# Attention phase: order of the GpSimd prologue (first-step rotary work and the LayerNorm rstd computations)

A Trainium2 kernel in raw Bass, reviewed for correctness before it was run.

## The reference

~~~python
import numpy as np
import jax
import jax.numpy as jnp
def _softmax(x, axis=-1):
    return jax.nn.softmax(x, axis=axis)
def _gelu(x):
    return jax.nn.gelu(x, approximate=True)
def _silu(x):
    return jax.nn.silu(x)
def _sigmoid(x):
    return jax.nn.sigmoid(x)
def _layernorm(x, axis=-1, eps=1e-05):
    m = jnp.mean(x, axis=axis, keepdims=True)
    v = jnp.var(x, axis=axis, keepdims=True)
    return (x - m) / jnp.sqrt(v + eps)
def _scatter_add(tgt, idx, src, axis=0):
    return tgt.at[idx].add(src)
def _segment_sum(src, seg, n):
    return jax.ops.segment_sum(src, seg, n)
kernel_name = 'mk_macaron_d1_jaxref_r8_adf06d'
def setup_inputs(seed: int=0):
    np.random.seed(seed)
    _w = jnp.asarray
    def _L0_attn_setup():
        import jax, jax.numpy as jnp
        import numpy as np
        HIDDEN = 256
        NUM_HEADS = 16
        NUM_KV_HEADS = 4
        HEAD_DIM = 128
        ROPE_BASE = 10000.0
        def apply_rope(x):
            B, H, S, D = x.shape
            half = D // 2
            inv_freq = 1.0 / ROPE_BASE ** (jnp.arange(half, dtype=jnp.float32) / half)
            ang = jnp.arange(S, dtype=jnp.float32)[:, None] * inv_freq[None, :]
            cos = jnp.cos(ang).astype(x.dtype)
            sin = jnp.sin(ang).astype(x.dtype)
            x1, x2 = (x[..., :half], x[..., half:])
            return jnp.concatenate([x1 * cos - x2 * sin, x1 * sin + x2 * cos], axis=-1)
        key = jax.random.key(seed)
        ks = jax.random.split(key, 6)
        B, S = (2, 256)
        sd = 1.0 / np.sqrt(HIDDEN)
        x = jax.random.normal(ks[0], (B, S, HIDDEN), dtype=jnp.float32)
        wq = jax.random.normal(ks[1], (NUM_HEADS * HEAD_DIM, HIDDEN), dtype=jnp.float32) * sd
        wk = jax.random.normal(ks[2], (NUM_KV_HEADS * HEAD_DIM, HIDDEN), dtype=jnp.float32) * sd
        wv = jax.random.normal(ks[3], (NUM_KV_HEADS * HEAD_DIM, HIDDEN), dtype=jnp.float32) * sd
        wo = jax.random.normal(ks[4], (HIDDEN, NUM_HEADS * HEAD_DIM), dtype=jnp.float32) * sd
        key_weights = jnp.ones((NUM_HEADS,), dtype=jnp.float32)
        return {'x': x, 'wq': wq, 'wk': wk, 'wv': wv, 'wo': wo, 'key_weights': key_weights}
    _L0_attn_in = _L0_attn_setup()
    def _L0_ffn_setup():
        import jax, jax.numpy as jnp
        import numpy as np
        TOP_K = 2
        EPS = 1e-06
        key = jax.random.key(seed)
        ks = jax.random.split(key, 5)
        B, S, D, E = (4, 256, 256, 8)
        sd = 1.0 / np.sqrt(D)
        return {'x': jax.random.normal(ks[0], (B, S, D), jnp.float32), 'router_w': jax.random.normal(ks[1], (D, E), jnp.float32) * sd, 'router_b': jnp.zeros((E,), jnp.float32), 'expert_w': jax.random.normal(ks[2], (E, D, D), jnp.float32) * sd, 'expert_b': jnp.zeros((E, D), jnp.float32), 'proj_w': jax.random.normal(ks[3], (D, D), jnp.float32) * sd, 'proj_b': jnp.zeros((D,), jnp.float32), 'norm_w': jnp.ones((D,), jnp.float32)}
    _L0_ffn_in = _L0_ffn_setup()
    _d = {'L0_attn_x': _L0_attn_in['x'], 'L0_attn_wq': _L0_attn_in['wq'], 'L0_attn_wk': _L0_attn_in['wk'], 'L0_attn_wv': _L0_attn_in['wv'], 'L0_attn_wo': _L0_attn_in['wo'], 'L0_attn_key_weights': _L0_attn_in['key_weights'], 'L0_ffn_router_w': _L0_ffn_in['router_w'], 'L0_ffn_router_b': _L0_ffn_in['router_b'], 'L0_ffn_expert_w': _L0_ffn_in['expert_w'], 'L0_ffn_expert_b': _L0_ffn_in['expert_b'], 'L0_ffn_proj_w': _L0_ffn_in['proj_w'], 'L0_ffn_proj_b': _L0_ffn_in['proj_b'], 'L0_ffn_norm_w': _L0_ffn_in['norm_w']}
    _x0 = _d['L0_attn_x']
    _d['L0_attn_x'] = jax.random.normal(jax.random.fold_in(jax.random.key(seed), 1), (4, 512, 256), dtype=_x0.dtype)
    del _x0
    return _d
def reference(L0_attn_x, L0_attn_wq, L0_attn_wk, L0_attn_wv, L0_attn_wo, L0_attn_key_weights, L0_ffn_router_w, L0_ffn_router_b, L0_ffn_expert_w, L0_ffn_expert_b, L0_ffn_proj_w, L0_ffn_proj_b, L0_ffn_norm_w):
    def _L0_attn_ref(x, wq, wk, wv, wo, key_weights):
        import jax, jax.numpy as jnp
        import numpy as np
        HIDDEN = 256
        NUM_HEADS = 16
        NUM_KV_HEADS = 4
        HEAD_DIM = 128
        ROPE_BASE = 10000.0
        def apply_rope(x):
            B, H, S, D = x.shape
            half = D // 2
            inv_freq = 1.0 / ROPE_BASE ** (jnp.arange(half, dtype=jnp.float32) / half)
            ang = jnp.arange(S, dtype=jnp.float32)[:, None] * inv_freq[None, :]
            cos = jnp.cos(ang).astype(x.dtype)
            sin = jnp.sin(ang).astype(x.dtype)
            x1, x2 = (x[..., :half], x[..., half:])
            return jnp.concatenate([x1 * cos - x2 * sin, x1 * sin + x2 * cos], axis=-1)
        B, S, _ = x.shape
        g = NUM_HEADS // NUM_KV_HEADS
        scale = HEAD_DIM ** (-0.5)
        q = (x @ wq.T).reshape(B, S, NUM_HEADS, HEAD_DIM).transpose(0, 2, 1, 3)
        k = (x @ wk.T).reshape(B, S, NUM_KV_HEADS, HEAD_DIM).transpose(0, 2, 1, 3)
        v = (x @ wv.T).reshape(B, S, NUM_KV_HEADS, HEAD_DIM).transpose(0, 2, 1, 3)
        q = apply_rope(q)
        k = apply_rope(k)
        k = jnp.repeat(k, g, axis=1)
        v = jnp.repeat(v, g, axis=1)
        k = k * key_weights[None, :, None, None]
        scores = jnp.einsum('bhqd,bhkd->bhqk', q, k) * scale
        causal = jnp.triu(jnp.ones((S, S), dtype=bool), k=1)
        scores = jnp.where(causal, -jnp.inf, scores)
        attn = jax.nn.softmax(scores, axis=-1)
        out = jnp.einsum('bhqk,bhkd->bhqd', attn, v)
        out = out.transpose(0, 2, 1, 3).reshape(B, S, NUM_HEADS * HEAD_DIM)
        return out @ wo.T
    def _L0_ffn_ref(x, router_w, router_b, expert_w, expert_b, proj_w, proj_b, norm_w):
        import jax, jax.numpy as jnp
        import numpy as np
        TOP_K = 2
        EPS = 1e-06
        B, S, D = x.shape
        E = router_b.shape[0]
        logits = jnp.einsum('bsd,de->bse', x, router_w) + router_b
        topk_vals, topk_idx = jax.lax.top_k(logits, TOP_K)
        topk_w = jax.nn.softmax(topk_vals, axis=-1)
        full_w = jnp.sum(jax.nn.one_hot(topk_idx, E, dtype=x.dtype) * topk_w[..., None], axis=-2)
        xf = x.reshape(-1, D)
        h = jnp.einsum('td,edf->etf', xf, expert_w) + expert_b[:, None, :]
        expert_out = jax.nn.silu(h)
        combined = jnp.einsum('etf,te->tf', expert_out, full_w.reshape(-1, E)).reshape(B, S, D)
        out = jnp.einsum('bsd,df->bsf', combined, proj_w) + proj_b
        y = x + out
        rms = jnp.sqrt(jnp.mean(y * y, axis=-1, keepdims=True) + EPS)
        return norm_w * (y / rms)
    x = L0_attn_x
    x = x + 0.5 * _L0_ffn_ref(_layernorm(x, axis=-1), L0_ffn_router_w, L0_ffn_router_b, L0_ffn_expert_w, L0_ffn_expert_b, L0_ffn_proj_w, L0_ffn_proj_b, L0_ffn_norm_w)
    x = x + _L0_attn_ref(_layernorm(x, axis=-1), L0_attn_wq, L0_attn_wk, L0_attn_wv, L0_attn_wo, L0_attn_key_weights)
    x = x + 0.5 * _L0_ffn_ref(_layernorm(x, axis=-1), L0_ffn_router_w, L0_ffn_router_b, L0_ffn_expert_w, L0_ffn_expert_b, L0_ffn_proj_w, L0_ffn_proj_b, L0_ffn_norm_w)
    return x
_drawn_inputs = setup_inputs
def setup_inputs(seed=0):
    import zlib
    import numpy as np
    out = dict(_drawn_inputs(seed))
    spreads = {'L0_attn_key_weights': (1.0, 0.2),
     'L0_ffn_router_b': (0.0, 0.1),
     'L0_ffn_expert_b': (0.0, 0.271),
     'L0_ffn_proj_b': (0.0, 0.1),
     'L0_ffn_norm_w': (1.0, 0.2)}
    factors = {}
    for name, (base, spread) in spreads.items():
        noise = np.random.default_rng([zlib.crc32(name.encode()), seed]).standard_normal(out[name].shape)
        drawn = base * np.exp(spread * noise) if base else spread * noise
        out[name] = jnp.asarray(drawn.astype(out[name].dtype))
    for name, factor in factors.items():
        out[name] = (out[name] * factor).astype(out[name].dtype)
    return out
~~~

## The kernel before

This version passed the check below.

Parts that the change does not touch are left out, as marked.

~~~python
from contextlib import ExitStack
import numpy as np
import concourse.bass as bass
from concourse import mybir
F32 = mybir.dt.float32
F32R = mybir.dt.float32r
U32 = mybir.dt.uint32
ALU = mybir.AluOpType
ACT = mybir.ActivationFunctionType
P = 128
D = 256
C = D // P
BATCH, SEQ = 4, 512
TOKENS = BATCH * SEQ
TILES = TOKENS // P
BT = SEQ // P
HEADS, KV, HD = 16, 4, 128
G = HEADS // KV
NR = G + 1
E = 8
LN_EPS = 1e-5
RMS_EPS = 1e-6
QKV = (G + 2) * HD
GW = C * QKV + G * D
COLS = C * E + C * D + E * C
ROWS = 2 * D + 2 * E + HEADS
BIG = 1e30
ROPE_BASE = 10000.0
# ... lines 29 to 34 left out
def ffn_phase(nc, tag, d, shared, step_sems, passed, first, split, out):
    x, ident, z, zh, zl, e_raw, wa_hi, wa_lo, cosT, sinT, ga, gb, gc, vT = shared
    raw_done, vt_done, wb_in, swap_in = step_sems
    with ExitStack() as ctx:
        def sb(name, shape, dt=F32):
            return ctx.enter_context(nc.sbuf_tensor(f"{tag}_{name}", shape, dt))
        def ps(name, shape):
            return ctx.enter_context(nc.psum_tensor(f"{tag}_{name}", shape, F32))
        def sem(name):
            return ctx.enter_context(nc.semaphore(f"{tag}_{name}"))
# ... lines 45 to 100 left out
        RING = len(ex_ps)
# ... lines 102 to 104 left out
        SUMS = (1, 2, 3, 5, 7)
        ACC = C * len(SUMS)
        PAIRS = C * 2
        GATE = 20
        LAST = BATCH - 1
# ... lines 110 to 170 left out
        def _(pool):
# ... lines 172 to 175 left out
            pool.tensor_tensor(warm[:, 1], warm[:, 0], mhalf[:], ALU.pow).then_inc(half_set, 1)
            def rstd(j):
                pool.wait_ge(ln_var, j - J0 + 1)
                pool.tensor_tensor(rs[:], ve[:], mhalf[:], ALU.pow).then_inc(rstd_done, 1)
# ... lines 180 to 198 left out
            def body(i, prev, more):
                if more or first:
                    rstd(i + 1)
                if prev:
                    inverse_rms(i - 1)
# ... lines 204 to 222 left out
            if first:
                rstd(0)
            pool.wait_ge(rows_in, 16)
            residual(0)
# ... lines 227 to 230 left out
            if first:
                rstd(BATCH + 1)
            for u in range(2):
                pool.wait_ge(rms, LAST + u + 1)
# ... lines 235 to 599 left out
                    expert(i, 0)
                    logits_back(i)
                    expert(i, 1)
                else:
                    expert(i, 0)
                    pe.wait_ge(r_split, 3)
                    router(i)
                    expert(i, 1)
                    logits_back(i)
                if prev:
                    expert(i, 2)
                weights_T(i)
                if prev:
                    project(i - 1)
                else:
                    pe.wait_ge(pick_done, 1)
                select(i, 0, prev)
                if not prev:
                    expert(i, 2)
                expert(i, 3)
                select(i, 1, prev)
                if more or first:
                    transpose_z(i + 1)
                select(i, 2, prev)
                expert(i, 4)
                select(i, 3, prev)
                expert(i, 5)
                select(i, 4, prev)
                expert(i, 6)
                select(i, 5, prev)
                select(i, 6, prev)
                expert(i, 7)
                select(i, 7, prev)
            if first:
                pe.wait_ge(ident_in, 16)
                transpose_z(0)
                pe.wait_ge(r_split, 3)
            body(0, False, True)
            pe.wait_ge(p_split, 1)
            with pe.Fori(1, LAST) as i:
                body(i, True, True)
            body(LAST, True, False)
            if first:
                pe.wait_ge(wa_in, 32)
                pe.wait_ge(zlo_done, C * (BATCH + 1))
                step_project(0)
                step_project(1)
            project(LAST)
            if first:
                transpose_z(BATCH + 1)
                pe.wait_ge(wb_in, 32)
                for k in range(2, NR + 1):
                    step_project(k)
def attention_phase(nc, d, shared, step_sems, passed, split):
    x, ident, z, zh, zl, _, wa_hi, wa_lo, cosT, sinT, ga, gb, gc, vT = shared
    raw_done, vt_done, wb_in, swap_in = step_sems
    wb, raw, swap = step_buffers(ga, gb, gc)
    with ExitStack() as ctx:
        def sb(name, shape, dt=F32):
            return ctx.enter_context(nc.sbuf_tensor(f"at_{name}", shape, dt))
        def ps(name, shape):
            return ctx.enter_context(nc.psum_tensor(f"at_{name}", shape, F32))
        def sem(name):
            return ctx.enter_context(nc.semaphore(f"at_{name}"))
        STEPS = KV * BATCH
        OFF = [P * (i * (i + 1) // 2) for i in range(BT)]
        TRI = OFF[-1] + BT * P
        QT = (3, 2, 0, 1)
        FILL = (((0, 0, 4 * P),), ((1, 0, 3 * P), (3, 3 * P, P)), ((2, 0, 2 * P),))
        NF = len(FILL)
        FCOL, FLEN = (0, SEQ, 2 * SEQ), (SEQ, SEQ, 2 * P)
        mask = sb("mask", [P, SEQ])
        st, mv, ve, rs = sb("st", [P, BT, 6]), sb("mv", [P, 3, BT, 2]), sb("ve", [P, 3, BT]), sb("rs", [P, 3, BT])
        mhalf, warm = sb("mhalf", [P, BT]), sb("warm", [P, BT])
        wa = (wa_hi, wa_lo)
        wo = [sb(f"wo{n}", [P, G, D], F32R) for n in range(2)]
        rot = [sb(f"rot{n}", [P, SEQ]) for n in range(2)]
        kh, kl = sb("kh", [P, 2, SEQ], F32R), sb("kl", [P, 2, SEQ], F32R)
        qh, ql = sb("qh", [P, G, SEQ], F32R), sb("ql", [P, G, SEQ], F32R)
        vh, vl = sb("vh", [P, BT, HD], F32R), sb("vl", [P, BT, HD], F32R)
        sm = [sb(f"sm{n}", [P, TRI]) for n in range(2)]
        pr = [sb(f"pr{n}", [P, TRI]) for n in range(2)]
        low, tot, inv = ([sb(f"{n}{k}", [P, BT]) for k in range(2)] for n in ("low", "tot", "inv"))
        pth = [sb(f"pth{n}", [P, TRI], F32R) for n in range(2)]
        ptl = [sb(f"ptl{n}", [P, TRI], F32R) for n in range(2)]
        oh, ol = sb("oh", [P, G, SEQ], F32R), sb("ol", [P, G, SEQ], F32R)
        pj = [ps(f"pj{n}", [P, SEQ]) for n in range(2)]
        sc = [ps(f"sc{n}", [P, SEQ]) for n in range(3)]
        pt = [ps(f"pt{n}", [P, SEQ]) for n in range(2)]
        o_ps = ps("o", [P, SEQ])
        PLACE = {3: (0, 0), 2: (1, 0), 0: (1, 3 * P), 1: (2, 0)}
        mask_in, wa_in, wo_in = (sem(n) for n in ("mask_in", "wa_in", "wo_in"))
        ln_stats, ln_aggr, ln_var, rstd_done, z_done = (sem(n) for n in ("ln_stats", "ln_aggr", "ln_var", "rstd_done", "z_done"))
        half_set = sem("half_set")
        tz_done, zhi_done, zlo_done = (sem(n) for n in ("tz_done", "zhi_done", "zlo_done"))
        pj_ready, sc_ready, pt_ready, o_ready = (sem(n) for n in ("pj_ready", "sc_ready", "pt_ready", "o_ready"))
        qh_done, vh_done, vl_done = (sem(n) for n in ("qh_done", "vh_done", "vl_done"))
        ex_done, hi_done, lo_done, oh_done, ol_done = (sem(n) for n in ("ex_done", "hi_done", "lo_done", "oh_done", "ol_done"))
        mx_done, inv_done, nm_done, xu_done = (sem(n) for n in ("mx_done", "inv_done", "nm_done", "xu_done"))
        sin_done, sum_done, ql_done, early = (sem(n) for n in ("sin_done", "sum_done", "ql_done", "early"))
        NORMS = ((0, BATCH - 2, pj), (1, BATCH - 1, pj), (2, 0, sc[:2]))
        EARLY = 3
        WA0 = 32
        LO0 = 2
        OL0 = 1
        K, Q0, V, Q1, VT, Q2, Q3 = range(7)
        BANK = {K: 0, Q0: 1, V: 0, Q1: 1, VT: 0, Q2: 1, Q3: 1}
        OUT_BANK = (1, 0)
        QFILL = (K, Q0, Q1, Q2, Q3)
        NEXT = (Q1, V, "W0", "W1", Q2, Q3, "K", "Q0", VT)
        BEFORE = 3
        FULL, BASE = len(NEXT), BEFORE + len(NEXT) - 2
        TAIL = BASE + FULL * (STEPS - 3)
        def proj_fill(t, k):
            if isinstance(t, int) and t == 0:
                return BEFORE
            if k in (K, Q0):
                if isinstance(t, int) and t < 3:
                    return 1 + k if t == 1 else BEFORE + 5 + k
                return BASE + FULL * (t - 3) + 7 + k
            if isinstance(t, int) and t == 1:
                return BEFORE + 1 + [Q1, V, Q2, Q3, None, None, VT].index(k)
            if isinstance(t, int) and t == STEPS - 1 and k == VT:
                return TAIL + FULL - 2
            return BASE + FULL * (t - 2) + 1 + NEXT.index(k)
        def out_fill(s, u):
            if isinstance(s, int) and s >= STEPS - 2:
                return TAIL + FULL - 2 + 2 * (s - (STEPS - 2)) + u + 1
            return BASE + FULL * s + 3 + u
        block = ctx.enter_context(nc.Block())
        @block.sync
        def _(sp):
            def load_proj(g, to, cols, done):
                for n in range(2):
                    src = split[bass.ds(g, 1), n, :, 0:C * QKV].rearrange("o p (c n) -> (o p) c n", c=C)
                    sp.dma_start(to[n][:, :, :].bitcast(F32), src[:, :, cols]).then_inc(done, 16)
            def load_wo(g):
                for n in range(2):
                    sp.dma_start(wo[n][:].rearrange("p h n -> p (h n)").bitcast(F32),
                                 split[bass.ds(g, 1), n, :, C * QKV:GW].rearrange("o p n -> (o p) n")).then_inc(wo_in, 16)
            FIRST, LATER = slice(0, 2 * HD), slice(2 * HD, QKV)
            def swaps(s, new_wo=None, new_proj=None):
                for r in range(NR):
                    sp.wait_ge(raw_done, NR * s + r + 1).then_inc(passed, 1)
                    sp.dma_start(swap[r][0:HD // 2, :], raw[r][HD // 2:HD, :]).then_inc(swap_in[r], 16)
                    sp.dma_start(swap[r][HD // 2:HD, :], raw[r][0:HD // 2, :]).then_inc(swap_in[r], 16)
                    if r == 1 and new_proj is not None:
                        load_proj(new_proj, wa, FIRST, wa_in)
                    if r == 3 and new_wo is not None:
                        load_wo(new_wo)
                    if r == NR - 1 and new_proj is not None:
                        load_proj(new_proj, wb, LATER, wb_in)
            sp.dma_start(mask[:], d["mask"]).then_inc(mask_in, 16)
            load_wo(0)
            with sp.Fori(1, BATCH - 1) as s:
                swaps(s)
            swaps(BATCH - 1, new_proj=1)
            with sp.Fori(1, KV - 1) as g:
                swaps(BATCH * g)
                swaps(BATCH * g + 1, new_wo=g)
                swaps(BATCH * g + 2)
                swaps(BATCH * g + 3, new_proj=g + 1)
            last = BATCH * (KV - 1)
            swaps(last)
            swaps(last + 1, new_wo=KV - 1)
            with sp.Fori(last + 2, STEPS) as s:
                swaps(s)
        @block.gpsimd
        def _(pool):
            def rest(s, r):
                pool.wait_ge(qh_done, NR * s + r + 1)
                to, lead = ((kl, kh) if r == 0 else (ql, qh))
                k = bass.ds(s % 2, 1) if r == 0 else slice(r - 1, r)
                pool.tensor_tensor(to[:, k, :], rot[r % 2][:].unsqueeze(1), lead[:, k, :].bitcast(F32),
                                   ALU.subtract).then_inc(ql_done, 1)
            def rotate(s, r):
                if r >= 2:
                    pool.wait_ge(ql_done, NR * s + r - 1)
                elif not (isinstance(s, int) and s == 0):
                    pool.wait_ge(ql_done, NR * s)
                pool.wait_ge(raw_done, NR * s + r + 1)
                pool.tensor_tensor(rot[r % 2][:], raw[r], cosT[:], ALU.mult)
                pool.wait_ge(swap_in[r], 32 * s + 32)
                pool.tensor_tensor(swap[r], swap[r], sinT[:], ALU.mult).then_inc(sin_done, 1)
                pool.wait_ge(sin_done, NR * s + r + 1)
                if isinstance(s, int) and s == 0 and r == EARLY:
                    pool.wait_ge(qh_done, EARLY)
                pool.tensor_tensor(rot[r % 2][:], rot[r % 2][:], swap[r], ALU.add).then_inc(sum_done, 1)
            def rstd(k):
                pool.wait_ge(ln_var, k + 1)
                pool.tensor_tensor(rs[:, k], ve[:, k], mhalf[:], ALU.pow).then_inc(rstd_done, 1)
            def rope(s):
                rotate(s, 0)
                for r in range(1, NR):
                    rest(s, r - 1)
                    rotate(s, r)
            pool.memset(mhalf[:], -0.5).then_inc(half_set, 1)
            pool.wait_ge(half_set, 1)
            pool.sem_inc(sin_done, EARLY)
            rotate(0, EARLY)
            rstd(0)
            rstd(1)
            for r in range(EARLY + 1, NR):
                rest(0, r - 1)
                rotate(0, r)
            with pool.Fori(1, STEPS) as s:
                rest(s - 1, NR - 1)
                rope(s)
            rest(STEPS - 1, NR - 1)
            rstd(2)
        @block.vector
        def _(dve):
            dve.sem_inc(wa_in, WA0)
            dve.sem_inc(lo_done, LO0)
            dve.sem_inc(ol_done, OL0)
            def norm_stats(k, b, banks):
                if k == 2:
                    dve.wait_ge(xu_done, 2 * (STEPS - BATCH + b + 1))
                for t in range(BT):
                    dve.bn_stats(st[:, t, :], x[:, b * BT + t, :]).then_inc(ln_stats, 1)
                dve.wait_ge(ln_stats, k * BT + BT)
                for t in range(BT):
                    dve.bn_aggr(mv[:, k, t, :], st[:, t, :]).then_inc(ln_aggr, 1)
                dve.wait_ge(ln_aggr, k * BT + BT)
                dve.tensor_scalar(ve[:, k], mv[:, k, :, 1], LN_EPS, None, ALU.add).then_inc(ln_var, 1)
            def norm_rows(k, b, banks):
                dve.wait_ge(rstd_done, k + 1)
                if k == 1:
                    dve.wait_ge(tz_done, C)
                for t in range(BT):
                    dve.tensor_scalar(z[:, t, :], x[:, b * BT + t, :], mv[:, k, t, 0:1], rs[:, k, t:t + 1],
                                      ALU.subtract, ALU.mult).then_inc(z_done, 1)
            def z_rest(k, b, banks):
                for c in range(C):
                    dve.wait_ge(zhi_done, C * k + c + 1)
                    to = slice(b * SEQ, (b + 1) * SEQ)
                    dve.tensor_tensor(zl[:, c, to], banks[c][:], zh[:, c, to].bitcast(F32), ALU.subtract).then_inc(zlo_done, 1)
            def mask_min(n, h):
                for k, i in enumerate(QT):
                    bank, col = PLACE[i]
                    if k == 0 and not (isinstance(n, int) and n < 2):
                        dve.wait_ge(ex_done, BT * (n - 1)).then_inc(passed, 1)
                    if col == 0:
                        dve.wait_ge(sc_ready, 3 * n + bank + 1).then_inc(passed, 1)
                    w = (i + 1) * P
                    dve.tensor_tensor_reduce(out=sm[h % 2][:, OFF[i]:OFF[i] + w], in0=sc[bank][:, col:col + w],
                                             in1=mask[:, SEQ - w:SEQ], scale=1.0, scalar=3e38, op0=ALU.add, op1=ALU.min,
                                             accum_out=low[h % 2][:, i:i + 1]).then_inc(mx_done, 1)
            def normalise(n, h):
                dve.wait_ge(ex_done, BT * n + BT)
                dve.reciprocal(inv[h % 2][:], tot[h % 2][:]).then_inc(inv_done, 1)
                dve.wait_ge(inv_done, n + 1)
                for i in range(BT):
                    a = pr[h % 2][:, OFF[i]:OFF[i] + (i + 1) * P]
                    dve.tensor_scalar(a, a, inv[h % 2][:, i:i + 1], None, ALU.mult).then_inc(nm_done, 1)
            def prob_rest(n, h, k):
                dve.wait_ge(hi_done, NF * n + k + 1)
                cols = slice(FCOL[k], FCOL[k] + FLEN[k])
                dve.tensor_tensor(ptl[h % 2][:, cols], pt[(NF * h + k) % 2][:, 0:FLEN[k]], pth[h % 2][:, cols].bitcast(F32),
                                  ALU.subtract).then_inc(lo_done, 1)
            def out_rest(n, h):
                dve.wait_ge(oh_done, n + 1)
                dve.tensor_tensor(ol[:, h, :], o_ps[:], oh[:, h, :].bitcast(F32), ALU.subtract).then_inc(ol_done, 1)
            def value_rest(s):
                dve.wait_ge(vh_done, s + 1)
                dve.tensor_tensor(vl[:].rearrange("p t d -> p (t d)"), pj[BANK[VT]][:],
                                  vh[:].rearrange("p t d -> p (t d)").bitcast(F32), ALU.subtract).then_inc(vl_done, 1)
            def add_output(s, part=0):
                for u in range(2):
                    dve.wait_ge(pj_ready, out_fill(s, u) + 2 * part)
                    xb = x[:, bass.ds((s % BATCH) * BT + 2 * u, 2), :]
                    dve.tensor_tensor(xb, pj[OUT_BANK[u]][:].rearrange("p (t d) -> p t d", t=2), xb, ALU.add).then_inc(xu_done, 1)
            def step(s, first, last):
                for h in range(G):
                    n = G * s + h
                    h1, h2 = (h + 1) % G, (h + 2) % G
                    more1, more2 = not last or h + 1 < G, not last or h + 2 < G
                    if more2:
                        mask_min(n + 2, h2)
                    if more1:
                        prob_rest(n + 1, h1, 0)
                        prob_rest(n + 1, h1, 1)
                    if first and h == 0:
                        norm_rows(*NORMS[0])
                    if more2:
                        normalise(n + 2, h2)
                    if h == 0 and not first:
                        add_output(s - 1)
                    if h == G - 1 and last:
                        add_output(s)
                    out_rest(n, h)
                    if h == G - 1 and not last:
                        value_rest(s + 1)
                    if more1:
                        prob_rest(n + 1, h1, 2)
                    if first and h < 2:
                        z_rest(*NORMS[h])
                        if h == 0:
                            norm_rows(*NORMS[1])
                    if last and h == 1:
                        norm_stats(*NORMS[2])
                        norm_rows(*NORMS[2])
                    if last and h == 2:
                        z_rest(*NORMS[2])
            def early_cos(r):
                dve.wait_ge(raw_done, r + 1)
                dve.tensor_tensor(rot[r % 2][:], raw[r], cosT[:], ALU.mult).then_inc(early, 1)
            def early_sum(r):
                dve.wait_ge(swap_in[r], 32)
                dve.tensor_tensor(swap[r], swap[r], sinT[:], ALU.mult).then_inc(early, 1)
                dve.wait_ge(early, 2 * r + 2)
                dve.tensor_tensor(rot[r % 2][:], rot[r % 2][:], swap[r], ALU.add).then_inc(sum_done, 1)
            def early_rest(r):
                to, lead = (kl[:, 0, :], kh[:, 0, :]) if r == 0 else (ql[:, r - 1, :], qh[:, r - 1, :])
                dve.wait_ge(qh_done, r + 1)
                dve.tensor_tensor(to, rot[r % 2][:], lead.bitcast(F32), ALU.subtract).then_inc(ql_done, 1)
            early_cos(0)
            early_sum(0)
            early_cos(1)
            early_sum(1)
            early_rest(0)
            early_rest(1)
            dve.wait_ge(ql_done, 1)
            early_cos(2)
            early_sum(2)
            early_rest(2)
            dve.wait_ge(mask_in, 16)
            mask_min(0, 0)
            norm_stats(*NORMS[0])
            normalise(0, 0)
            mask_min(1, 1)
            prob_rest(0, 0, 0)
            prob_rest(0, 0, 1)
            norm_stats(*NORMS[1])
            normalise(1, 1)
            prob_rest(0, 0, 2)
            value_rest(0)
            step(0, True, False)
            with dve.Fori(1, STEPS - 1) as s:
                step(s, False, False)
            step(STEPS - 1, False, True)
            add_output(STEPS - 1, 1)
        @block.scalar
        def _(act):
            def z_lead(k, b, banks):
                for c in range(C):
                    act.wait_ge(tz_done, C * k + c + 1)
                    act.activation(zh[:, c, b * SEQ:(b + 1) * SEQ], banks[c][:], ACT.Copy).then_inc(zhi_done, 1)
            def raw_out(s, r):
                if not (isinstance(s, int) and s == 0):
                    act.wait_ge(sum_done, NR * (s - 1) + r + 1)
                act.wait_ge(pj_ready, proj_fill(s, QFILL[r]))
                act.activation(raw[r], pj[BANK[QFILL[r]]][:], ACT.Copy).then_inc(raw_done, 1)
            def rotated_lead(s, r):
                act.wait_ge(sum_done, NR * s + r + 1)
                to = kh[:, bass.ds(s % 2, 1), :] if r == 0 else qh[:, r - 1:r, :]
                act.activation(to, rot[r % 2][:].unsqueeze(1), ACT.Copy).then_inc(qh_done, 1)
            def value_out(s):
                act.wait_ge(pj_ready, proj_fill(s, V))
                act.activation(vT[:], pj[BANK[V]][:], ACT.Copy).then_inc(vt_done, 1)
            def value_lead(s):
                act.wait_ge(pj_ready, proj_fill(s, VT))
                act.activation(vh[:].rearrange("p t d -> p (t d)"), pj[BANK[VT]][:], ACT.Copy).then_inc(vh_done, 1)
            def exps(n, h, tiles=QT):
                for i in tiles:
                    k = QT.index(i)
                    act.wait_ge(mx_done, BT * n + k + 1)
                    if k == 0 and not (isinstance(n, int) and n < 2):
                        act.wait_ge(pt_ready, NF * (n - 1))
                    cols = slice(OFF[i], OFF[i] + (i + 1) * P)
                    act.activation(pr[h % 2][:, cols], sm[h % 2][:, cols], ACT.Exp, bias=low[h % 2][:, i:i + 1],
                                   scale=-1.0, accum_out=tot[h % 2][:, i:i + 1]).then_inc(ex_done, 1)
            def prob_lead(n, h, k):
                act.wait_ge(pt_ready, NF * n + k + 1)
                cols = slice(FCOL[k], FCOL[k] + FLEN[k])
                act.activation(pth[h % 2][:, cols], pt[(NF * h + k) % 2][:, 0:FLEN[k]], ACT.Copy).then_inc(hi_done, 1)
            def out_lead(n, h):
                act.wait_ge(o_ready, n + 1)
                act.activation(oh[:, h, :], o_ps[:], ACT.Copy).then_inc(oh_done, 1)
            def step(s, first, ahead):
                for h in range(G):
                    n = G * s + h
                    h1, h2 = (h + 1) % G, (h + 2) % G
                    more1, more2 = ahead or h + 1 < G, ahead or h + 2 < G
                    if more2:
                        exps(n + 2, h2, QT[:1])
                    if more1:
                        prob_lead(n + 1, h1, 0)
                    if more2:
                        exps(n + 2, h2, QT[1:2])
                    if more1:
                        prob_lead(n + 1, h1, 1)
                    if h == 0 and ahead:
                        raw_out(s + 1, 2)
                        value_out(s + 1)
                    if more2:
                        exps(n + 2, h2, QT[2:])
                    if h in (1, 2) and ahead:
                        raw_out(s + 1, h + 2)
                    if h == G - 1 and ahead == 2:
                        raw_out(s + 2, 0)
                        raw_out(s + 2, 1)
                    if h == 0 and ahead:
                        if not first:
                            rotated_lead(s + 1, 0)
                        rotated_lead(s + 1, 1)
# ... lines 1006 to 1197 left out
def macaron_kernel(nc, d, out):
    with ExitStack() as ctx:
        shared = [ctx.enter_context(nc.sbuf_tensor(name, shape, dt)) for name, shape, dt in (
# ... lines 1201 to 1214 left out
        step_sems = [ctx.enter_context(nc.semaphore(n)) for n in
# ... lines 1216 to 1218 left out
        passed = ctx.enter_context(nc.semaphore("passed"))
        split = nc.dram_tensor("attn_split", [KV, 2, P, GW], F32, kind="Internal").ap()
# ... lines 1221 to 1240 left out
def kernel(**inputs):
# ... lines 1242 to 1264 left out
    d = {k: nc.dram_tensor(f"in_{k}", v.shape, mybir.dt.from_np(v.dtype), kind="ExternalInput").ap() for k, v in arrays.items()}
    out = nc.dram_tensor("out_x", (TOKENS, D), F32, kind="ExternalOutput").ap()
# ... lines 1267 to 1270 left out
~~~

## The change

Step 0 of attention splits its rotary work. VectorE rotates K, Q0 and Q1, and GpSimd rotates Q2 (`EARLY` = 3) and then Q3. The two `rstd` calls serve attention's own LayerNorm, for the x blocks `BATCH - 2` and `BATCH - 1` in `NORMS`, and wait for VectorE statistics that arrive well into the first softmax. Issuing `rest(0, 3)` and `rotate(0, 4)` ahead of them lets GpSimd finish step 0's rotations without idling on `ln_var`, and the rstd values should still be ready when `norm_rows` asks for them.

~~~diff
--- before.py
+++ after.py
@@ -796,13 +796,13 @@
             pool.memset(mhalf[:], -0.5).then_inc(half_set, 1)
             pool.wait_ge(half_set, 1)
             pool.sem_inc(sin_done, EARLY)
             rotate(0, EARLY)
-            rstd(0)
-            rstd(1)
             for r in range(EARLY + 1, NR):
                 rest(0, r - 1)
                 rotate(0, r)
+            rstd(0)
+            rstd(1)
             with pool.Fori(1, STEPS) as s:
                 rest(s - 1, NR - 1)
                 rope(s)
             rest(STEPS - 1, NR - 1)
~~~

## The check

The check is the build for the chip, then a run in the instruction-level simulator with its race detector on. The run must end, and the outputs must be finite and agree with the reference within bounds. The ways it can end:

A. it passes
B. a data race: two accesses to the same memory (SBUF, PSUM or DRAM) that nothing orders, a PSUM bank conflict among them
C. a semaphore race: a wait that different increments can meet, or an increment or clear that is not ordered with a wait and can change what the wait sees
D. deadlock or hang: instructions wait on each other for ever, whether the build finds the cycle, the simulator stops, or the run times out
E. NaN or inf turns up in an output or on the way
F. wrong values: finite, but they differ from the reference by more than the check allows
G. a read of memory that was never written or still holds another tile's data, or an access out of bounds
H. the build refuses the kernel: no space, an operand or instruction that the hardware rules do not allow, or a check of the builder such as low-precision accumulation
I. the chip stops the program with an error

## The review, before the run

The new GpSimd order is `rotate(0,3)`, `rest(0,3)`, `rotate(0,4)`, `rstd(0)`, `rstd(1)`, then the loop. No operand changes, so the risk lies in what the two `ln_var` waits used to order.

**Deadlock.**
- `rest(0,3)` needs `qh_done` ≥ 4, which is ScalarE's `rotated_lead(0,3)`. That lead needs `sum_done` ≥ 4, and the fourth increment comes from `rotate(0,3)`.
- `rotate(0,4)` needs `ql_done` ≥ 3, `raw_done` ≥ 5 and `swap_in[4]` ≥ 32. The raw rows and swaps of step 0 come from the previous phase, since SP here starts at step 1.
- VectorE first waits on `rstd_done` in `norm_rows(*NORMS[0])`, after `mask_min(2, 2)`. That call already needs head 2's query, so it already sits behind `rest(0,3)`.
- `rstd(1)` needs `ln_var` ≥ 2, set before VectorE enters `step(0)`. No cycle found.

**Counts.**
- `sin_done`: 3 by `sem_inc`, then 4 and 5, matching the waits.
- `sum_done`: VectorE gives 1 to 3. GpSimd gives 4 only after `pool.wait_ge(qh_done, EARLY)`, so the order across the two engines is forced.
- `rstd_done` has GpSimd as its only producer. `ve`, `mv` and `rs` have a separate slice per k. Safe.

**`ql_done`, the doubtful place.** Before the loop two engines increment it: VectorE three times (`early_rest(0)`, `(1)`, `(2)`) and GpSimd once in `rest(0,3)`. `rotate(0,4)` then waits for `NR*0 + 4 - 1` = 3. That wait stands for `early_rest(2)`, which reads `rot[0]`, the buffer `rotate(0,4)` overwrites.

Before the change, `rest(0,3)` followed `rstd(0)` and `rstd(1)`. `ln_var` ≥ 1 comes from `norm_stats`, later on VectorE than `early_rest(2)`. GpSimd's increment was therefore always the fourth.

Now the chain into `rest(0,3)` is `qh_done` ≥ 4, `rotated_lead(0,3)`, `sum_done` ≥ 4, `rotate(0,3)`, `qh_done` ≥ 3. The last link is also what releases `early_rest(2)`. It says that ScalarE has read Q1's rotation, not that VectorE has subtracted it.

The shown code therefore allows 1 + 1 from VectorE plus 1 from GpSimd to make 3, with `early_rest(2)` still pending. The wait would be met by a different increment, and `rot[0]` could be overwritten under its reader. A TensorE wait for three finished remainders before head 1's scores would have the same ambiguity.

Simulated timing probably puts VectorE first. A race detector judges the missing order rather than the timing.

**What could close it.** If ScalarE issues `exps(0, 0)` before `rotated_lead(0, 3)`, then `mx_done` from `mask_min(0, 0)` orders `early_rest(2)` ahead of `rest(0,3)`. ScalarE's prologue is not shown. No visible line supplies that edge, whereas `sum_done` got an explicit guard for the same mix of producers.

**Other buffers.**
- `rot[1]`: `rest(0,3)` reads it after `qh_done` ≥ 4, so the sum has landed.
- `ql[:, 2]`: written earlier than before, with no earlier reader in this phase.
- `swap[4]` and `raw[4]`: `raw_out(1, 4)` still waits for `sum_done` ≥ 5.
- From the loop on, GpSimd has passed `ln_var` ≥ 2, so all VectorE `ql_done` increments are behind it.
- Numerics, shapes, dtypes and PSUM use are unchanged.

Least trusted: `pool.wait_ge(ql_done, NR * s + r - 1)` at s = 0, r = 4, behind a `rest(0, 3)` that no visible line orders after `early_rest(2)`.

A 0.36, B 0.07, C 0.49, D 0.04, E 0.005, F 0.015, G 0.01, H 0.005, I 0.005.

Forecast: C.

## The result

The version failed with a semaphore race.

~~~text
SemaphoreRace: Pool (I-2363) increments semaphore 203:at_ql_done from 3 to 4 and is not ordered after PE (I-3518)'s wait for it >= 3, which can be met by DVE (I-2492) (incremented it to 3) and also by this update: on hardware the wait may pass after either.
~~~

## The repair

A later version passed the same check. Against the failing version:

~~~diff
--- before.py
+++ after.py
@@ -791,18 +791,19 @@
             def rope(s):
                 rotate(s, 0)
                 for r in range(1, NR):
                     rest(s, r - 1)
                     rotate(s, r)
             pool.memset(mhalf[:], -0.5).then_inc(half_set, 1)
             pool.wait_ge(half_set, 1)
             pool.sem_inc(sin_done, EARLY)
             rotate(0, EARLY)
+            pool.wait_ge(ql_done, EARLY)
             for r in range(EARLY + 1, NR):
                 rest(0, r - 1)
                 rotate(0, r)
             rstd(0)
             rstd(1)
             with pool.Fori(1, STEPS) as s:
                 rest(s - 1, NR - 1)
                 rope(s)
             rest(STEPS - 1, NR - 1)
~~~

## Why

**The fault.** `ql_done` counts finished remainders, and in step 0 two engines raise it. VectorE gives three increments, from `early_rest(0)`, `early_rest(1)` and `early_rest(2)`. GpSimd gives the fourth, from `rest(0, 3)`, the first `rest` call of the prologue loop. A wait for 3 means "K, Q0 and Q1 are done" only while GpSimd's increment cannot be among the first three.

**What ordered it before.** `rest(0, 3)` stood behind `rstd(0)` and `rstd(1)`, which wait for `ln_var` 1 and 2. VectorE raises these in `norm_stats(*NORMS[0])` and `norm_stats(*NORMS[1])`, both after `early_rest(2)` in its program. The second also follows `mask_min(1, 1)`, which waits for head 1's scores. The LayerNorm waits thus carried an order for `ql_done` that no line stated.

**What is left after the move.** `rest(0, 3)` waits only for `qh_done` ≥ 4. Traced back:
- ScalarE's `rotated_lead(0, 3)` needs `sum_done` ≥ 4.
- The fourth `sum_done` comes from `rotate(0, 3)`.
- `rotate(0, 3)` has waited for `qh_done` ≥ 3 (`pool.wait_ge(qh_done, EARLY)`) and for `ql_done` ≥ 2.

`early_rest(2)` starts from the same `qh_done` ≥ 3. From there VectorE's subtract runs beside GpSimd's add, ScalarE's copy and GpSimd's subtract, with no printed line joining the two paths.

**The message.** In the run VectorE came first: I-2492 took the semaphore to 3, and GpSimd's I-2363 took it from 3 to 4. TensorE's wait for ≥ 3 (I-3518) could also have been met by two VectorE increments plus GpSimd's one. The checker objects to that missing order, although the simulated sequence was the harmless one.

GpSimd's own wait in `rotate(0, 4)`, `pool.wait_ge(ql_done, NR * s + r - 1)` = 3, has the same weakness. It should keep `rot[0]` from being overwritten while `early_rest(2)` reads it, yet GpSimd's own increment could complete the count. The message does not name this wait, and the evidence does not show whether the checker would have reported it next.

**The repair.** Its one line, `pool.wait_ge(ql_done, EARLY)`, stands after `rotate(0, EARLY)` and before the first `rest`. At that point GpSimd has not yet raised `ql_done`, so 3 can only mean three VectorE increments. GpSimd's increment is then always 3 to 4. Any wait for ≥ 3, TensorE's or GpSimd's own, now implies that `early_rest(2)` is finished.

This is a cure: the order it adds is the one the counts assume. It does not force TensorE's wait to pass before GpSimd's increment. It makes every value of 3 or more include all three VectorE increments, and the checker accepted that. The two `rstd` calls stay where the change put them; with this wait in place, that position passes the check.

**Not settled.** TensorE's and ScalarE's code for this prologue is left out. That I-3518 guards head 1's scores is an inference from the count of K, Q0 and Q1. The failure itself indicates that ScalarE's left-out prologue does not order `rotated_lead(0, 3)` after `early_rest(2)`.

## On a chip

It could do harm on a chip: if GpSimd's increment overtook `early_rest(2)`, `rotate(0, 4)` could overwrite `rot[0]` under VectorE's read, giving wrong scores. This rests on the code, on the tool's "on hardware the wait may pass after either", and on the Trainium skill's "Trainium Architecture — The Big Picture", which says that engines run in parallel and synchronise only through semaphores. VectorE has one subtract to do against three operations on the other path, so the bad order may be rare; no run shows it.

## The review in hindsight

The review was right in both letter and cause. The deciding step was tracing the new chain into `rest(0,3)` back to `qh_done` ≥ 3 and seeing that this same value releases `early_rest(2)`, so that "1 + 1 from VectorE plus 1 from GpSimd" can make 3. Comparing this with the explicit guard on `sum_done` gave further support.

Its emphasis differed a little from the tool. It trusted least GpSimd's own wait in `rotate(0, 4)` and mentioned the TensorE wait only as a possible second case, while the tool reported the TensorE wait. TensorE's code is left out, so it could hardly rank the two.

One thing it left unsaid about the old order: `ln_var` ≥ 2 also followed `mask_min(1, 1)` and so head 1's scores, which made the protection that was removed stronger than "always the fourth". The 0.36 left for a pass came from ScalarE's unseen prologue, a fair reserve.

## What to carry to other kernels

Before moving a wait, list everything it orders on its engine, not only the data it is named for: here a LayerNorm wait also kept a rotary counter sound. When two engines raise one semaphore, show for each threshold that stands for the earlier producer's share alone that the later producer cannot add its increment before that share is complete. If nothing shows it, one candidate is to let the later producer wait on that same semaphore for the full earlier count before its first increment, as the repair does; then check that no other increment can make up that count and that the earlier share does not itself wait for the later producer.
